# A change to a kernel

A Trainium2 kernel in Tile for eight cores. Each change is traced through the code before it is run; then its result is given, and at the end why.

## The inputs

From the reference program:

~~~python
kernel_name = 'mk_seq_preln_d2_jaxref_r8_d79041'
~~~

The reference program's inputs, by name, type and shape, before any split over the cores:

~~~text
L0_attn_x: bfloat16 [1, 2048, 128]
L0_attn_Wq: bfloat16 [128, 128]
L0_attn_Wk: bfloat16 [128, 128]
L0_attn_Wv: bfloat16 [128, 128]
L0_attn_Wo: bfloat16 [128, 128]
L0_ffn_router_w: bfloat16 [8, 128]
L0_ffn_gate_w: bfloat16 [8, 352, 128]
L0_ffn_up_w: bfloat16 [8, 352, 128]
L0_ffn_down_w: bfloat16 [8, 128, 352]
L1_attn_w_qkv: bfloat16 [128, 3072]
L1_attn_w_conv: bfloat16 [16, 1, 13, 1]
L1_attn_w_fc: bfloat16 [1024, 128]
L1_attn_b_fc: bfloat16 [128]
L1_ffn_gate_w: bfloat16 [8, 128]
L1_ffn_wg: bfloat16 [8, 64, 128]
L1_ffn_wu: bfloat16 [8, 64, 128]
L1_ffn_wd: bfloat16 [8, 128, 64]
L1_ffn_sg: bfloat16 [64, 128]
L1_ffn_su: bfloat16 [64, 128]
L1_ffn_sd: bfloat16 [128, 64]
~~~

## The kernel

This version passes the check below. Parts that the changes do not touch are left out, as marked.

~~~python
import numpy as np
import ml_dtypes
import concourse.bass as bass
from concourse import mybir
BF = mybir.dt.bfloat16
FH = mybir.dt.float16
F32 = mybir.dt.float32
ACT = mybir.ActivationFunctionType
ALU = mybir.AluOpType
AX = mybir.AxisListType
LNEXP = "natural_log_exp_and_others"
GROUPS = [list(range(8))]
CORES = ("core_a", "core_b", "hbm")
NEG = -30000.0
def input_shard_spec():
    return {
        "L0_ffn_gate_w": (CORES, None, None),
        "L0_ffn_up_w": (CORES, None, None),
        "L0_ffn_down_w": (CORES, None, None),
        "L1_attn_w_fc": (CORES, None),
        "L1_ffn_wg": (CORES, None, None),
        "L1_ffn_wu": (CORES, None, None),
        "L1_ffn_wd": (CORES, None, None),
    }
def _slopes():
    return np.power(2.0, -8.0 * np.linspace(0.0, 1.0, 16)).astype(np.float32)
def _tables():
# ... lines 28 to 31 left out
    kc[..., 5] = 1.0
    pos = (128 * np.arange(3)[None, :] + np.arange(128)[:, None] - 192).astype(np.float32)
    al = -pos[:, :, None] * sl[None, None, :]
    hi = al.astype(b).astype(np.float32)
    mid = (al - hi).astype(b).astype(np.float32)
    lo = (al - hi - mid).astype(b).astype(np.float32)
    kc[..., 1], kc[..., 2], kc[..., 3] = hi, mid, lo
    i = np.arange(128)
    a, j = i[:, None] % 32, np.arange(32)[None, :]
    msk = np.concatenate([np.where(j >= a, 0.0, NEG), np.where(j < a, 0.0, NEG)], axis=1)
    k, q = i[:, None], i[None, :]
    tri = np.concatenate([np.where(k >= q, 0.0, NEG), np.where(k < q, 0.0, NEG)], axis=1)
    win = np.concatenate([np.where(k >= q, 2.0, 0.0), np.where(k < q, 2.0, 0.0)], axis=1)
    cb = np.concatenate([kc.reshape(128, 384), msk, tri], axis=1)
    selm = np.zeros((128, 2, 16), np.float32)
    for r in range(6):
# ... lines 48 to 56 left out
    for p in range(8):
        for m in range(128):
# ... lines 59 to 61 left out
            if side == 1 and p < 7 and row < 6:
                rs[p, row, 1, m] = 1.0
    ch = np.concatenate([win, selm.reshape(128, 32)], axis=1)
    return cb, ch, vt, rs.reshape(8, 16, 256)
def kernel(tc, ins, outs):
    nc = tc.nc
    out = outs[0]
    V, S, G, T = nc.vector, nc.scalar, nc.gpsimd, nc.tensor
# ... lines 70 to 74 left out
    vpad = nc.dram_tensor("vpad_scratch", [2368], FH)
    ET = mybir.EngineType
    with tc.sbuf_pool(name="sb", bufs=1) as sb, tc.psum_pool(name="ps", bufs=1) as pp, tc.manual_schedule(
        engines={ET.PE, ET.Activation, ET.DVE, ET.Pool}
    ):
        def ps(shape, dt=F32, tag="ps", bufs=6, name="pst"):
            return pp.tile(shape, dt, tag=tag, bufs=bufs, name=name)
        def acc(shape, dt=F32, name="acc"):
            return pp.tile(shape, dt, tag="acc", bufs=2, name=name)
        def st(shape, dt, name):
            return sb.tile(shape, dt, name=name)
        def rt(shape, dt, tag, bufs):
            return sb.tile(shape, dt, name=tag, tag=tag, bufs=bufs)
        def mm(o, l, r, start=True, stop=True):
            T.matmul(o, lhsT=l, rhs=r, start=start, stop=stop, skip_group_check=True)
        pid = nc.sync.partition_id()
        pidg = G.partition_id()
        x3 = st([128, 3, 128], BF, "x3")
        xin = ins["L0_attn_x"]
        wl0 = st([128, 4, 128], BF, "wl0")
        for i, n in enumerate(("Wq", "Wk", "Wv")):
            S.dma_start(out=wl0[:, i, :], in_=ins["L0_attn_" + n][:, :])
        cb = st([128, 704], BF, "cb")
        S.dma_start(out=cb[:], in_=cb_d[:, :])
        nc.sync.dma_start(out=x3[:, 0:2, :], in_=xin[0, bass.ds(pid * 256, 256), :].rearrange("(t p) c -> p t c", p=128))
        nc.sync.dma_start(out=x3[:, 2, :], in_=xin[0, bass.ds((pid * 256 + 256) % 2048, 128), :])
        kconst = cb[:, 0:384].rearrange("p (c h e) -> p c h e", c=3, h=16)
# ... lines 102 to 116 left out
        nc.sync.dma_start(out=vt[:], in_=vt_d[bass.ds(pid, 1), :, :].rearrange("o p t -> (o p) t"))
        nc.sync.dma_start(out=wl0[:, 3, :], in_=ins["L0_attn_Wo"][:, :])
        qkvw = st([128, 3, 128], BF, "qkvw")
        nc.sync.dma_start(
# ... lines 121 to 138 left out
        nc.sync.dma_start(out=rselh[:], in_=rs_d[bass.ds(pid, 1), :, :].rearrange("o p t -> (o p) t"))
        bfc = st([128, 128], BF, "bfc")
        nc.sync.dma_start(out=bfc[:], in_=ins["L1_attn_b_fc"][:].unsqueeze(0).broadcast_to((128, 128)))
        S.preload_act_table_set(LNEXP)
        identf = st([128, 128], F32, "identf")
        G.memset(identf[:], 1.0)
        G.affine_select(out=identf[:], in_=identf[:], pattern=[[1, 128]], compare_op=ALU.is_equal, fill=0.0, base=0, channel_multiplier=-1)
        ident = st([128, 128], BF, "ident")
        V.tensor_copy(ident[:], identf[:])
        zer = st([128, 512], BF, "zer")
        V.memset(zer[:], 0.0)
        cen_t = st([128, 128], BF, "cen")
        V.tensor_scalar(cen_t[:], identf[:], -1.0 / 128, None, op0=ALU.add)
        cen = cen_t[:]
        identh = st([128, 128], FH, "identh")
        V.tensor_copy(identh[:], identf[:])
        mT = st([128, 256], BF, "mT")
        V.memset(mT[:], 0.0)
        mhalf = st([128, 1], F32, "mhalf")
        V.memset(mhalf[:], -0.5)
        epsc = st([128, 1], F32, "epsc")
        V.memset(epsc[:], 1e-5)
        qk = st([128, 3, 32, 32], BF, "qk")
        qp = qk[:, :, 0:16, :]
        kp = qk[:, :, 16:32, :]
        V.memset(qk[:, 0:2, 0:16, 24:32], 0.0)
        V.memset(qk[:, 0:2, 0:16, 25:29], 1.0)
        vaug = st([128, 3, 16, 17], FH, "vaug")
        V.memset(vaug[:, :, :, 16:17], 1.0)
        onesh = st([128, 4, 64], FH, "onesh")
        th = st([128, 16, 12], FH, "th")
# ... lines 170 to 184 left out
        for t in range(13):
            if t == 6:
                G.tensor_scalar(vph[:, t : t + 1], wcv[:, 12 - t : 13 - t], 1.0, None, op0=ALU.add)
            else:
                G.tensor_copy(vph[:, t : t + 1], wcv[:, 12 - t : 13 - t])
        nc.sync.dma_start(out=vpad[0:127].unsqueeze(0), in_=vz[0:1, 0:127])
        nc.sync.dma_start(out=vpad[127:2367].rearrange("(h n) -> h n", h=16), in_=vph[:, 0:140])
        band = st([128, 16, 140], FH, "band")
# ... lines 193 to 222 left out
        ) as cc:
            def allgather(k, dst, src):
                inc = cc.remote_dma_broadcast_einops(dst[:], src[:], remote_sem=cc.sems[k], repeat="R p f -> S p R f")
                cc.wait_inc(cc.sems[k], inc, acquire=[dst[:]])
            def run(tasks):
                for t in tasks:
                    t()
            def warm(n, t=None):
                w_ = ps([128, 512], name="warm") if t is None else t
                w2 = w_[:] if len(w_.shape) == 2 else w_[:].rearrange("p a b -> p (a b)")
                for _ in range(n):
                    mm(w2, ident[:, 0 : w_.shape[0]], zer[:, 0 : w2.shape[1]])
            qkvT = st([128, 3, 128], BF, "qkvT")
            fown = st([128, 2, 128], FH, "fown")
            shT = st([128, 2, 128], BF, "shT")
            rwT = st([128, 16], F32, "rwT")
            rwb = st([128, 16], BF, "rwb")
            wr0 = st([128, 8], F32, "wr0")
            xTf = st([128, 256], F32, "xTf")
            woT = st([128, 128], F32, "woT")
            bt = {}
            def b_gu_t(t, n):
                tp = ps([128, 352], BF, name="tp")
                for j in range(4):
                    T.transpose(tp[:, 88 * j : 88 * j + 88], t[:, j, :], ident[0:88, 0:88])
                bt[n] = tp
            def b_gu_c(n, o):
                S.copy(wa_own[:, o : o + 352], bt[n][:])
            def b_down_t():
                tp = ps([128, 3, 128], BF, name="tp")
                for j in range(3):
                    m = 96 if j == 2 else 128
                    T.transpose(tp[0:m, j, :], down_own[:, 128 * j : 128 * j + m], ident[:])
                bt["d"] = tp
            def b_down_c():
                tp = bt["d"]
                S.copy(wa_own[:, 704:960], tp[:, 0:2, :].rearrange("p a b -> p (a b)"))
                S.copy(wa_own[0:96, 960:1088], tp[0:96, 2, :])
                allgather(0, wa, wa_own)
            def b_qkvT():
                tp = ps([128, 4, 128], BF, name="tp")
                for i in range(3):
                    T.transpose(tp[:, i, :], qkvw[:, i, :], ident[:])
                T.transpose(tp[:, 3, :], wl0[:, 3, :], ident[:])
                S.copy(qkvT[:], tp[:, 0:3, :])
                S.copy(woT[:], tp[:, 3, :])
            def b_m():
                for hp in range(2):
                    m_ps = ps([128, 256], name="m_ps")
                    r = slice(64 * hp, 64 * hp + 64)
                    mm(m_ps[:, 0:128], qkvT[r, 0, :], qkvT[r, 1, :], start=True)
                    mm(m_ps[:, 128:256], qkvT[r, 1, :], qkvT[r, 0, :], start=False)
                    S.activation(wb_own[:, 256 * hp : 256 * hp + 256], m_ps[:], ACT.Copy, scale=0.125)
                allgather(1, wb, wb_own)
            def b_f():
                for hp in range(2):
                    f_ps = ps([128, 128], name="f_ps")
                    r = slice(64 * hp, 64 * hp + 64)
                    mm(f_ps[:], qkvT[r, 2, :], wfc[r, :])
                    S.copy(fown[:, hp, :], f_ps[:])
            def b_wc():
                tp = ps([128, 4, 128], BF, name="tp")
                T.transpose(tp[:, 0, :], f1w[:], ident[:])
                T.transpose(tp[:, 1, :], shw[:], ident[:])
                T.transpose(tp[0:64, 2, :], wds[:, 0, :], ident[:])
                T.transpose(tp[64:128, 2, :], wds[:, 0, :], ident[:])
                T.transpose(tp[0:64, 3, :], wds[:, 1, :], ident[:])
                f1T = st([128, 256], BF, "f1T")
                S.copy(f1T[:], tp[:, 0:2, :].rearrange("p a b -> p (a b)"))
                S.copy(wc_own[:, 128:256], tp[:, 2, :])
                S.copy(shT[0:64, 1, :], tp[0:64, 3, :])
                bt["f1T"] = f1T
            def b_wc2():
                f1T = bt["f1T"]
                c_ps = ps([128, 256], name="cen_ps")
                mm(c_ps[:], cen, f1T[:])
                S.copy(wc_own[:, 0:128], c_ps[:, 0:128])
                S.copy(shT[:, 0, :], c_ps[:, 128:256])
                allgather(2, wc, wc_own)
            def b_rw():
                tp = ps([128, 16], BF, name="tp")
                T.transpose(tp[:], rw[:], ident[0:16, 0:16])
                S.copy(rwb[:], tp[:])
            def b_rw2():
                c_ps = ps([128, 16], name="rw_ps")
                mm(c_ps[:], cen, rwb[:])
                S.copy(rwT[:], c_ps[:])
                o_ps = ps([128, 8], name="wr_ps")
                mm(o_ps[:], wof[:], rwT[:, 0:8])
                S.copy(wr0[:], o_ps[:])
                S.copy(xTf[:], xTb[:, 0:2, :].rearrange("p a b -> p (a b)"))
            def b_th():
                th_ps = ps([128, 16, 12], name="th_ps")
                mm(th_ps[:, :, 0:6], rselh[:, 0:128], band[0:16, :, 128:134])
                mm(th_ps[:, :, 6:12], rselh[:, 128:256], band[0:16, :, 122:128])
                for g in range(4):
                    S.copy(th[32 * g : 32 * g + 32, 4 * g : 4 * g + 4, :], th_ps[32 * g : 32 * g + 32, 4 * g : 4 * g + 4, :])
            def ln_stats(a, name):
                mv = st([128, 2], F32, name + "_mv")
                bs = st([128, 6], F32, name + "_bs")
                V.bn_stats(bs[:], a)
                V.bn_aggr(mv[:], bs[:])
                ve = st([128, 1], F32, name + "_ve")
                V.tensor_scalar(ve[:], mv[:, 1:2], 1e-5, None, op0=ALU.add)
                rstd = st([128, 1], F32, name + "_rstd")
                G.tensor_tensor(rstd[:], ve[:], mhalf[:], op=ALU.pow)
                return mv, rstd
            warm(6)
            G.tensor_copy(wof[:], wl0[:, 3, :])
            w_ps = ps([128, 384], BF, name="w_ps")
            for i in range(3):
                T.transpose(w_ps[:, 128 * i : 128 * i + 128], wl0[:, i, :], ident[:])
            wT = st([128, 384], BF, "wT")
            V.tensor_copy(wT[:], w_ps[:])
            wc_ps = ps([128, 384], name="wc_ps")
            mm(wc_ps[:], cen, wT[:])
            wch = st([128, 384], BF, "wch")
            S.copy(wch[:], wc_ps[:])
            x_ps = ps([128, 3, 128], BF, name="x_ps")
            for c in range(3):
                T.transpose(x_ps[:, c, :], x3[:, c, :], ident[:])
            xTb = st([128, 3, 128], BF, "xTb")
            V.tensor_copy(xTb[:], x_ps[:])
            wcl = st([128, 384], BF, "wcl")
            V.tensor_tensor(wcl[:], wc_ps[:], wch[:], op=ALU.subtract)
            mv0 = st([128, 3, 2], F32, "mv0")
            for c in range(3):
                bs = st([128, 6], F32, f"bs0_{c}")
                V.bn_stats(bs[:], x3[:, c, :])
                V.bn_aggr(mv0[:, c, :], bs[:])
            thr = st([128, 3], F32, "thr")
            V.tensor_scalar(thr[:], mv0[:, :, 1], 1e-5, 1e-12, op0=ALU.add, op1=ALU.mult)
            V.tensor_scalar(qk[:, 2, 16:32, 28], qk[:, 2, 16:32, 24], vt[:, 1:2], None, op0=ALU.mult)
            r_pss = []
            for c in range(3):
                r_ps = ps([128, 48, 8], name="r_ps")
                r_pss.append(r_ps)
            for w_, st_ in ((wch, True), (wcl, False)):
                for c in range(3):
                    mm(r_pss[c][:].rearrange("p a b -> p (a b)"), xTb[:, c, :], w_[:], start=st_, stop=not st_)
            kT = st([128, 4, 3, 128], BF, "kT")
            qT1 = st([128, 2, 4, 128], BF, "qT1")
            qT2 = st([128, 2, 4, 128], BF, "qT2")
            sq, ss, sc, qh = [st([128, 3, 32, 8], F32, "sq"), st([128, 3, 32], F32, "ss"), st([128, 3, 32], F32, "sc"), st([128, 3, 32, 8], F32, "qh")]
            def tr4(src, dst, eng):
                tp = ps([128, 4, 128], BF, name="tp")
                for g in range(4):
                    T.transpose(tp[:, g, :], src[:, 4 * g : 4 * g + 4, :], ident[:])
                (S.copy if eng is S else V.tensor_copy)(dst, tp[:])
            b_gu_t(gown, "g")
            b_gu_t(uown, "u")
            warm(4)
            for c in range(3):
                S.activation(sq[:, c], r_pss[c][:, 0:32, :], ACT.Square)
            b_gu_c("g", 0)
            b_gu_c("u", 352)
            b_down_t()
            warm(4)
            def q_ss(c):
                V.tensor_reduce(ss[:, c], sq[:, c], axis=AX.X, op=ALU.add)
                V.tensor_scalar(ss[:, c], ss[:, c], thr[:, c : c + 1], None, op0=ALU.max)
            def q_sc(lo, hi):
                S.activation(sc[:, lo:hi], ss[:, lo:hi], ACT.Ln)
                S.activation(sc[:, lo:hi], sc[:, lo:hi], ACT.Exp, scale=-0.5)
            def q_qh(c):
                V.tensor_tensor(qh[:, c], r_pss[c][:, 0:32, :], sc[:, c].unsqueeze(2).broadcast_to((128, 32, 8)), op=ALU.mult)
                S.copy(qk[:, c, :, 0:8], qh[:, c])
            def q_lo(c):
                G.tensor_copy(kp[:, c, :, 8:16], qk[:, c, 16:32, 0:8])
                if c < 2:
                    G.tensor_copy(qp[:, c, :, 16:24], qk[:, c, 0:16, 0:8])
                V.tensor_tensor(kp[:, c, :, 16:24], qh[:, c, 16:32, :], kp[:, c, :, 0:8], op=ALU.subtract)
                if c < 2:
                    V.tensor_tensor(qp[:, c, :, 8:16], qh[:, c, 0:16, :], qp[:, c, :, 0:8], op=ALU.subtract)
            ln0 = st([128, 3], F32, "ln0")
            rstd0 = st([128, 3], F32, "rstd0")
            q_ss(0)
            q_ss(1)
            q_sc(0, 2)
            q_qh(0)
            q_qh(1)
            q_ss(2)
            S.activation(ln0[:], mv0[:, :, 1], ACT.Ln, bias=epsc[:])
            S.activation(rstd0[:], ln0[:], ACT.Exp, scale=-0.5)
            q_lo(0)
            q_lo(1)
            q_sc(2, 3)
            tr4(kp[:, 0], kT[:, :, 0, :], S)
            tr4(qp[:, 0], qT1[:, 0], V)
            tr4(kp[:, 1], kT[:, :, 1, :], V)
            q_qh(2)
            for c in range(3):
                S.activation(vaug[:, c, :, 0:8], r_pss[c][:, 32:48, :], ACT.Copy, scale=rstd0[:, c : c + 1])
            q_lo(2)
            for c in range(3):
                V.scalar_tensor_tensor(vaug[:, c, :, 8:16], in0=r_pss[c][:, 32:48, :], scalar=rstd0[:, c : c + 1], in1=vaug[:, c, :, 0:8], op0=ALU.mult, op1=ALU.subtract)
            b_down_c()
            nm = st([128, 2, 16], F32, "nm")
            mts = {}
            def max_mm(c, g2, hp):
                tiles = mts[c, g2, hp] = []
                for hh in (2 * hp, 2 * hp + 1):
                    s_ps = ps([128, 2, 160], name="s_ps")
                    edge = bass.AP(tensor=s_ps[:].tensor, offset=s_ps[:].offset, ap=[s_ps[:].ap[0], [160, 2], [128, 2], [1, 32]])
                    mm(edge, ident[:], msk64.unsqueeze(1).broadcast_to((128, 2, 2, 32)), stop=False)
                    tiles.append((hh, s_ps))
                for gi in range(2):
                    g = 2 * g2 + gi
                    for I in range(4):
                        for hh, s_ps in tiles:
                            r = slice(32 * hh, 32 * hh + 32)
                            keys = kT[r, g, c : c + 2, :].rearrange("p a b -> p (a b)")
                            T.matmul(
                                s_ps[32 * I : 32 * I + 32, gi, :], lhsT=qT1[r, c, g, 32 * I : 32 * I + 32], rhs=keys[:, 32 * I : 32 * I + 160],
                                start=False, stop=(gi == 1), skip_group_check=True, tile_position=(32 * hh, 32 * I),
                            )
            def max_red(c, g2, hp):
                for hh, s_ps in mts[c, g2, hp]:
                    h0 = 8 * g2 + hh
                    V.tensor_reduce(nm[:, c, h0 : h0 + 5 : 4], s_ps[:], axis=AX.X, op=ALU.max, negate=True)
            def max_fin(c, g2):
                v_ = slice(8 * g2, 8 * g2 + 8)
                V.tensor_copy(qp[:, c, v_, 24], nm[:, c, v_])
                V.tensor_tensor(qp[:, c, v_, 29], nm[:, c, v_], qp[:, c, v_, 24], op=ALU.subtract)
            def tr2(c, g2, eng):
                tp = ps([128, 2, 128], BF, name="tp")
                for k in range(2):
                    g = 2 * g2 + k
                    T.transpose(tp[:, k, :], qp[:, c, 4 * g : 4 * g + 4, :], ident[:])
                (S.copy if eng is S else V.tensor_copy)(qT2[:, c, 2 * g2 : 2 * g2 + 2, :], tp[:])
            o_pss = [acc([128, 16, 17], name=f"o_ps{c}") for c in range(2)]
            pend = []
            vms = []
            def vmask(n):
                for _ in range(n):
                    pT, pe = vms.pop(0)
                    V.tensor_tensor(pT[:], pe[:], win.unsqueeze(1).broadcast_to((128, 2, 2, 128)), op=ALU.min)
            def st_pair(c, g2, hp, engs=None):
                tiles = []
                late = g2 == 1 or hp == 1
                for hh in (2 * hp, 2 * hp + 1):
                    s_ps = ps([128, 2, 2, 128], name="st_ps")
                    if not late:
                        mm(s_ps[:], ident[:], tri.unsqueeze(1).broadcast_to((128, 2, 2, 128)), stop=False)
                    tiles.append((hh, s_ps))
                for gi in range(2):
                    g = 2 * g2 + gi
                    for seg in range(2):
                        for hh, s_ps in tiles:
                            r = slice(32 * hh, 32 * hh + 32)
                            mm(s_ps[:, gi, seg, :], kT[r, g, c + seg, :], qT2[r, c, g, :], start=(late and gi == 0 and seg == 0), stop=(gi == 1))
                for k, (hh, s_ps) in enumerate(tiles):
                    pT = rt([128, 2, 2, 128], FH, "pT", 12)
                    if late:
                        pe = rt([128, 2, 2, 128], FH, "pe", 5) if g2 == 1 else rt([128, 2, 2, 128], F32, "pe32", 4)
                        S.activation(pe[:], s_ps[:], ACT.Exp)
                    else:
                        S.activation(pT[:], s_ps[:], ACT.Exp)
                    eng = (engs or (G, V))[k] if g2 == 1 else G
                    if not late:
                        pass
                    elif eng is G:
                        G.affine_select(out=pT[:, :, 0, :], in_=pe[:, :, 0, :], pattern=[[0, 2], [-1, 128]], compare_op=ALU.is_ge, fill=0.0, base=0, channel_multiplier=1)
                        G.affine_select(out=pT[:, :, 1, :], in_=pe[:, :, 1, :], pattern=[[0, 2], [1, 128]], compare_op=ALU.is_ge, fill=0.0, base=-1, channel_multiplier=-1)
                    else:
                        vms.append((pT, pe))
                    pend.append((c, g2, hh, pT))
            seen = set()
            def pv(n):
                for _ in range(n):
                    c, g2, hh, pT = pend.pop(0)
                    for gi in range(2):
                        h = 4 * (2 * g2 + gi) + hh
                        for seg in range(2):
                            mm(o_pss[c][:, h, :], pT[:, gi, seg, :], vaug[:, c + seg, h, :], start=c not in seen, stop=True)
                            seen.add(c)
            def mx(c, g2, hp):
                max_mm(c, g2, hp)
                max_red(c, g2, hp)
            mx(0, 0, 0)
            tr4(kp[:, 2], kT[:, :, 2, :], S)
            mx(0, 0, 1)
            max_fin(0, 0)
            tr4(qp[:, 1], qT1[:, 1], S)
            mx(0, 1, 0)
            tr2(0, 0, S)
            mx(0, 1, 1)
            max_fin(0, 1)
            st_pair(0, 0, 0)
            tr2(0, 1, V)
            mx(1, 0, 0)
            st_pair(0, 0, 1)
            mx(1, 0, 1)
            max_fin(1, 0)
            st_pair(0, 1, 0)
            b_rw()
            tr2(1, 0, V)
            mx(1, 1, 0)
            st_pair(0, 1, 1)
            vmask(1)
            mx(1, 1, 1)
            max_fin(1, 1)
            pv(2)
            st_pair(1, 0, 0)
            vmask(1)
            tr2(1, 1, V)
            b_rw2()
            pv(2)
            st_pair(1, 0, 1)
            pv(4)
            x1 = st([128, 2, 128], F32, "x1")
            xn2 = st([128, 2, 128], BF, "xn2")
            xb = st([128, 2, 128], BF, "xb")
            msk = st([128, 2, 8], BF, "msk")
            def post(c):
                o_ps = o_pss[c]
                cs = slice(128 * c, 128 * c + 128)
                rden = st([128, 16], F32, f"rden{c}")
                V.reciprocal(rden[:], o_ps[:, :, 16])
                oh = st([128, 16, 8], F32, f"oh{c}")
                S.copy(oh[:], o_ps[:, :, 0:8])
                of = st([128, 16, 8], F32, f"of{c}")
                V.tensor_tensor(of[:], oh[:], o_ps[:, :, 8:16], op=ALU.add)
                V.tensor_tensor(of[:], of[:], rden[:].unsqueeze(2).broadcast_to((128, 16, 8)), op=ALU.mult)
                yield
                oT_ps = ps([128, 128], name="oT_ps")
                warm(12, oT_ps)
                T.transpose(oT_ps[:], of[:].rearrange("p a b -> p (a b)"), identf[:])
                oT = st([128, 128], F32, f"oT{c}")
                V.tensor_copy(oT[:], oT_ps[:])
                yield
                l_ps = ps([128, 8], name="l_ps")
                mm(l_ps[:], xTf[:, cs], rwT[:, 0:8], stop=False)
                a_ps = ps([128, 128], name="a_ps")
                warm(4, a_ps)
                mm(a_ps[:], oT[:], woT[:])
                mm(l_ps[:], oT[:], wr0[:], start=False)
                V.tensor_tensor(x1[:, c, :], a_ps[:], x3[:, c, :], op=ALU.add)
                mv, rstd = ln_stats(x1[:, c, :], f"ln2{c}")
                lmax = st([128, 1], F32, f"lmax{c}")
                V.tensor_reduce(lmax[:], l_ps[:], axis=AX.X, op=ALU.max)
                V.tensor_scalar(msk[:, c, :], l_ps[:], lmax[:], None, op0=ALU.is_equal)
                yield
                mT_ps = ps([8, 128], BF, name="mT_ps")
                T.transpose(mT_ps[:], msk[:, c, :], ident[:])
                V.tensor_copy(mT[0:8, cs], mT_ps[:])
                V.tensor_scalar(xn2[:, c, :], x1[:, c, :], mv[:, 0:1], rstd[:], op0=ALU.subtract, op1=ALU.mult)
                yield
                t_ps = ps([128, 128], BF, name="t_ps")
                T.transpose(t_ps[:], xn2[:, c, :], ident[:])
                V.tensor_copy(xb[:, c, :], t_ps[:])
                yield
            p0 = post(0)
            next(p0)
            st_pair(1, 1, 0)
            next(p0)
            b_qkvT()
            vmask(1)
            next(p0)
            st_pair(1, 1, 1)
            b_m()
            pv(4)
            next(p0)
            vmask(1)
            pv(2)
            next(p0)
            b_wc()
            pv(2)
            b_f()
            b_wc2()
            xm = st([128, 2, 8, 128], BF, "xm")
            xmm = st([128, 2, 8, 128], BF, "xmm")
            y_pss = []
            quads = []
            for e4 in range(2):
                quads.append(([(e, j) for e in (4 * e4, 4 * e4 + 1) for j in range(2)], 128))
                quads.append(([(e, j) for e in (4 * e4 + 2, 4 * e4 + 3) for j in range(2)], 128))
                quads.append(([(e, 2) for e in range(4 * e4, 4 * e4 + 4)], 96))
            work = [(c, u, m) for c in range(2) for u, m in quads]
            gs, hbs = {}, {}
            def gmm(i):
                c, units, m = work[i]
                g_ps = ps([128, 4, 128], name="g_ps")
                for k, (e, j) in enumerate(units):
                    mm(g_ps[0:m, k, :], wa[:, e, 128 * j : 128 * j + m], xb[:, c, :], start=(k == 0))
                sg = rt([128, 4, 128], BF, "sg", 4)
                S.activation(sg[0:m], g_ps[0:m], ACT.Silu)
                gs[i] = sg
            def umm(i):
                c, units, m = work[i]
                u_ps = ps([128, 4, 128], name="u_ps")
                for k, (e, j) in enumerate(units):
                    mm(u_ps[0:m, k, :], wa[:, e, 352 + 128 * j : 352 + 128 * j + m], xm[:, c, e, :], start=(k == 0))
                hb = rt([128, 4, 128], BF, "hb", 5)
                V.tensor_tensor(hb[0:m], u_ps[0:m], gs[i][0:m], op=ALU.mult)
                hbs[i] = hb
            def down(i):
                c, units, m = work[i]
                if i % 6 == 0:
                    y_pss.append(acc([128, 128], name="y_ps"))
                for k, (e, j) in enumerate(units):
                    mm(
                        y_pss[c][:], hbs[i][0:m, k, :], wa[0:m, e, 704 + 128 * j : 832 + 128 * j],
                        start=(i % 6 == 0 and k == 0), stop=(i % 6 == 5 and k == 3),
                    )
            def xmask(c, e4):
                b_ps = ps([128, 4, 128], name="b_ps")
                for k in range(4):
                    mm(b_ps[:, k, :], sel0[:, 4 * e4 + k, :], mT[:, 128 * c : 128 * c + 128], start=(k == 0))
                S.copy(xmm[:, c, 4 * e4 : 4 * e4 + 4, :], b_ps[:])
            def xmul(c, e4):
                v_ = slice(4 * e4, 4 * e4 + 4)
                V.tensor_tensor(xm[:, c, v_, :], xmm[:, c, v_, :], xb[:, c, :].unsqueeze(1).broadcast_to((128, 4, 128)), op=ALU.mult)
            p1 = post(1)
            next(p1)
            S.preload_act_table(ACT.Silu)
            next(p1)
            next(p1)
            xmask(0, 0)
            xmask(0, 1)
            warm(2)
            gmm(0)
            next(p1)
            xmul(0, 0)
            gmm(1)
            next(p1)
            xmul(0, 1)
            umm(0)
# ... lines 651 to 669 left out
            def post2a(c):
                V.tensor_tensor(x2[:, c, :], y_pss[c][:], x1[:, c, :], op=ALU.add)
                sts.append(ln_stats(x2[:, c, :], f"l1{c}"))
            def post2b(c):
                mv, rstd = sts[c]
                V.tensor_scalar(xna[:, c, 0:128], x2[:, c, :], mv[:, 0:1], rstd[:], op0=ALU.subtract, op1=ALU.mult)
            for i in range(4, 12):
                gmm(i)
# ... lines 678 to 692 left out
            wt = acc([128, 512], name="wt")
            warm(6, wt)
            mm(e_ps[:], xna[:, 0, 0:128], selm[:, 0:16], start=True, stop=False)
            mm(e_ps[:], xna[:, 1, 0:128], selm[:, 16:32], start=False, stop=True)
            V.tensor_copy(xe_own[:], e_ps[:])
            allgather(3, xT, xe_own)
            G.tensor_tensor(x2b[:], x2[:], bfc[:].unsqueeze(1).broadcast_to((128, 2, 128)), op=ALU.add)
            xt_ps = ps([128, 2, 128], FH, name="xt_ps")
            xr_ps = ps([128, 2, 128], name="xr_ps")
# ... lines 702 to 705 left out
            S.copy(xrT[:], xr_ps[:])
            warm(4, wt)
            xl = xT[:, :, 12:16]
            ko_ps = ps([128, 2, 32], name="ko_ps")
            for hp in range(2):
                mm(ko_ps[:, hp, :], wb_own[:, 256 * hp + 128 : 256 * hp + 256], xl)
            xlc = st([128, 32], FH, "xlc")
            V.tensor_copy(xlc[:].rearrange("p (a b) -> p a b", a=8), xl)
# ... lines 714 to 723 left out
            KT = st([128, 16, 32], FH, "KT")
# ... lines 725 to 729 left out
            QT = st([128, 512], FH, "QT")
            S.copy(QT[:], q_ps[:].rearrange("p a b -> p (a b)"))
            KTf = KT[:].rearrange("p a b -> p (a b)")
            s2o = ps([64, 32], name="s2o")
            for hp in range(2):
                mm(s2o[32 * hp : 32 * hp + 32, :], xlc[:], ko[:, hp, :])
            s2 = ps([128, 4, 32], name="s2")
            for hh in range(4):
# ... lines 738 to 741 left out
            def s1_mm(c):
                s1 = ps([128, 16, 32], name="s1")
                mm(s1[:].rearrange("p a b -> p (a b)"), xrT[:, c, :], KTf)
                s1s[c] = s1
            def s1_max(c):
                m1 = st([128, 16], F32, f"m1_{c}")
                V.tensor_reduce(m1[:], s1s[c][:], axis=AX.X, op=ALU.max)
                d1s[c] = m1
            def s1_sub(c):
                t1 = st([128, 16, 32], F32, f"t1_{c}")
                V.tensor_tensor(t1[:], s1s[c][:], d1s[c][:].unsqueeze(2).broadcast_to((128, 16, 32)), op=ALU.subtract)
                t1s[c] = t1
            def s1_nmax(c):
                m1 = st([128, 16], F32, f"m1_{c}")
                V.tensor_reduce(m1[:], s1s[c][:], axis=AX.X, op=ALU.max, negate=True)
                d1s[c] = (m1, st([128, 16, 32], F32, f"t1_{c}"), st([128, 16], F32, f"d1c_{c}"))
            def s1_expa(c, lo, hi):
                m1, t1, d1_ = d1s[c]
                for h in range(lo, hi):
                    S.activation(t1[:, h, :], s1s[c][:, h, :], ACT.Exp, bias=m1[:, h : h + 1], accum_out=d1_[:, h : h + 1])
            def s1_nrm(c):
                m1, t1, d1_ = d1s[c]
                V.reciprocal(d1_[:], d1_[:])
                G.tensor_tensor(a1[:, c], t1[:], d1_[:].unsqueeze(2).broadcast_to((128, 16, 32)), op=ALU.mult)
            def s1_exp(c):
                S.activation(t1s[c][:], t1s[c][:], ACT.Exp)
            def s1_sum(c):
                d1_ = st([128, 16], F32, f"d1c_{c}")
                V.tensor_reduce(d1_[:], t1s[c][:], axis=AX.X, op=ALU.add)
                V.reciprocal(d1_[:], d1_[:])
                G.tensor_tensor(a1[:, c], t1s[c][:], d1_[:].unsqueeze(2).broadcast_to((128, 16, 32)), op=ALU.mult)
            th1 = st([128, 4, 32], F32, "th1")
            a1h = st([128, 4, 32], FH, "a1h")
            def sh_mm():
                s1 = ps([128, 4, 32], name="s1h")
                for g in range(4):
                    mm(s1[32 * g : 32 * g + 32].rearrange("p a b -> p (a b)"), xh[:].rearrange("p a b -> p (a b)"), KTf[:, 128 * g : 128 * g + 128])
                s1s[2] = s1
            def sh_max():
                m1 = st([128, 4], F32, "m1_2")
                V.tensor_reduce(m1[:], s1s[2][:], axis=AX.X, op=ALU.max)
                d1s[2] = m1
            def sh_exp():
                V.tensor_tensor(th1[:], s1s[2][:], d1s[2][:].unsqueeze(2).broadcast_to((128, 4, 32)), op=ALU.subtract)
                S.activation(th1[:], th1[:], ACT.Exp)
            def sh_sum():
                d1_ = st([128, 4], F32, "d1c_2")
                V.tensor_reduce(d1_[:], th1[:], axis=AX.X, op=ALU.add)
                d1s[2] = d1_
            def sh_nrm():
                V.reciprocal(d1s[2][:], d1s[2][:])
                G.tensor_tensor(a1h[:], th1[:], d1s[2][:].unsqueeze(2).broadcast_to((128, 4, 32)), op=ALU.mult)
            nm3 = st([128, 4], F32, "nm3")
            p3 = st([128, 4, 256], FH, "p3")
            p3T = st([128, 2, 512], FH, "p3T")
            s3s = []
            def s3_mm():
                for g2 in range(2):
                    s3 = ps([128, 2, 256], name="s3")
                    for k in range(2):
                        g = 2 * g2 + k
                        mm(s3[:, k, :], QT[:, 128 * g : 128 * g + 128], xnT[:])
                    s3s.append(s3)
            def s3_max(g2):
                V.tensor_reduce(nm3[:, 2 * g2 : 2 * g2 + 2], s3s[g2][:], axis=AX.X, op=ALU.max, negate=True)
                for k in range(2):
                    g = 2 * g2 + k
                    S.activation(p3[:, g, :], s3s[g2][:, k, :], ACT.Exp, bias=nm3[:, g : g + 1])
            def s3_tr(g2):
                tp = ps([128, 2, 256], FH, name="tp")
                for c in range(2):
                    for k in range(2):
                        T.transpose(tp[:, c, 128 * k : 128 * k + 128], p3[:, 2 * g2 + k, 128 * c : 128 * c + 128], identh[:])
                S.copy(p3T[:, :, 256 * g2 : 256 * g2 + 256], tp[:])
            def s3_u(g2):
                u3 = ps([128, 2, 130], name="u3")
                for s_ in range(2):
                    for c in range(2):
                        mm(u3[:, s_, :], p3T[:, c, 256 * g2 + 128 * s_ : 256 * g2 + 128 * s_ + 128], xna[:, c, 0:130], start=(s_ == 0 and c == 0), stop=(c == 1))
                for k in range(2):
                    S.copy(a2a_oh[:, 4 * g2 + k : 4 * g2 + k + 3 : 2, 0:130], u3[64 * k : 64 * k + 64])
            def s3_mx():
                mm_ps = ps([64, 4, 2], name="mm_ps")
                mm(mm_ps[:, :, 0], identf[:, 0:64], nm3[:])
                mm(mm_ps[:, :, 1], identf[:, 64:128], nm3[:])
                S.copy(a2a_own[:, :, 65], mm_ps[:].rearrange("p a b -> p (a b)"))
            def s3_send():
                inc = cc.remote_dma_broadcast_einops(a2a[:], a2a_own[:], remote_sem=cc.sems[4], rearrange="R p S f -> S p R f")
                cc.wait_inc(cc.sems[4], inc, acquire=[a2a[:]])
            s3_mm()
            s1_mm(0)
            nmo = st([64, 1], F32, "nmo")
            V.tensor_reduce(nmo[:], s2o[:], axis=AX.X, op=ALU.max, negate=True)
            eo = st([64, 32], F32, "eo")
            so = st([64, 1], F32, "so")
            S.activation(eo[:], s2o[:], ACT.Exp, bias=nmo[:], accum_out=so[:])
            m2 = st([128, 4], F32, "m2")
            V.tensor_reduce(m2[:], s2[:], axis=AX.X, op=ALU.max)
            e2t = st([128, 4, 32], F32, "e2t")
            e2h = st([128, 4, 32], FH, "e2h")
            V.tensor_tensor(e2t[:], s2[:], m2[:].unsqueeze(2).broadcast_to((128, 4, 32)), op=ALU.subtract)
            S.activation(e2t[:], e2t[:], ACT.Exp)
            ro = st([64, 1], F32, "ro")
            V.reciprocal(ro[:], so[:])
            for hp in range(2):
                r = slice(32 * hp, 32 * hp + 32)
                V.tensor_scalar(abd[r, r], eo[r, :], ro[r, 0:1], None, op0=ALU.mult)
            at_ps = ps([64, 64], name="at_ps")
            T.transpose(at_ps[:], abd[:], identf[0:64, 0:64])
# ... lines 851 to 854 left out
            sm2 = st([128, 4], F32, "sm2")
            V.tensor_reduce(sm2[:], e2t[:], axis=AX.X, op=ALU.add)
            V.reciprocal(sm2[:], sm2[:])
            V.tensor_tensor(e2h[:], e2t[:], sm2[:].unsqueeze(2).broadcast_to((128, 4, 32)), op=ALU.mult)
# ... lines 859 to 869 left out
            def pinv():
                X = st([64, 128], F32, "X0")
                V.tensor_scalar(X[:, 64:128], abd[:], cinv[:, 0:1], None, op0=ALU.mult)
                V.tensor_scalar(X[:, 0:64], y0_ps[:], cinv[:, 0:1], -4.0, op0=ALU.mult, op1=ALU.mult)
                for it in range(6):
# ... lines 875 to 880 left out
                    B = st([64, 128], F32, f"B_{it}")
# ... lines 882 to 884 left out
                    D = st([64, 128], F32, f"D_{it}")
# ... lines 886 to 889 left out
                    X = Xn
# ... lines 891 to 893 left out
            def conv_main(g2):
                c_ps = ps([128, 2, 256], name="c_ps")
                c_pss.append(c_ps)
                for gi in range(2):
                    for hh in range(4):
                        h = 4 * (2 * g2 + gi) + hh
                        o_ = c_ps[32 * hh : 32 * hh + 32, gi, :]
                        mm(o_[:, 0:134], a1[:, 0, h, :], band[:, h, 6:140], start=(gi == 0), stop=False)
                        mm(o_[:, 122:256], a1[:, 1, h, :], band[:, h, 0:134], start=False, stop=False)
            def conv_halo(g2):
                for gi in range(2):
                    for hh in range(4):
                        h = 4 * (2 * g2 + gi) + hh
                        o_ = c_pss[g2][32 * hh : 32 * hh + 32, gi, :]
                        mm(o_[:, 0:6], a1h[:, hh, :], th[:, h, 0:6], start=False, stop=False)
                        mm(o_[:, 250:256], a1h[:, hh, :], th[:, h, 6:12], start=False, stop=(gi == 1))
                (V.tensor_copy if g2 else S.copy)(acT[:, 2 * g2 : 2 * g2 + 2, :], c_pss[g2][:])
# ... lines 911 to 914 left out
            def comb_w():
                mx = st([64, 1], F32, "mx")
                V.tensor_reduce(mx[:], a2a[:, :, 65], axis=AX.X, op=ALU.min)
                S.activation(wr[:], a2a[:, :, 65], ACT.Exp, bias=mx[:], scale=-1.0)
                G.tensor_tensor(dw[:], identf[0:64, 0:64].unsqueeze(1).broadcast_to((64, 8, 64)), wr[:].unsqueeze(2).broadcast_to((64, 8, 64)), op=ALU.mult)
            def comb(lo, hi):
                if lo == 0:
                    ucs.append(ps([64, 129], name="uc"))
                for r_ in range(lo, hi):
                    mm(ucs[0][:], dw[:, r_, :], a2a_h[:, r_, 0:129], start=(r_ == 0), stop=(r_ == 7))
            def comb_u():
                rl = st([64, 1], F32, "rl")
                V.reciprocal(rl[:], ucs[0][:, 128:129])
                V.tensor_scalar(un[:], ucs[0][:, 0:128], rl[:, 0:1], None, op0=ALU.mult)
            L = lambda f, *a: (lambda: f(*a))
            W = lambda n: L(warm, n, wt)
            xxT = acc([128, 256], name="xxT")
            yas = []
            def xxi(c):
                mm(xxT[:, 128 * c : 128 * c + 128], x2b[:, c, :], identf[:], start=(c == 0), stop=False)
            def yai(c, k):
                if k == 0:
                    yas.append(ps([128, 128], name="ya_ps"))
                mm(yas[c][:], perm[:, k, c, :], x2b[:, k, :], start=(k == 0), stop=False)
# ... lines 939 to 973 left out
            def ya(c):
                for r_ in range(8):
                    mm(yas[c][:], aT[:, r_ // 2, c, :], gall[:, r_, :], start=False, stop=(r_ == 7))
# ... lines 977 to 1071 left out
~~~

## The check

Each version is built for the chip and then run in the instruction-level simulator with its race detector on. The run must end, and the outputs must be finite and agree with the reference within bounds. A version can fail by a data race, a semaphore race, a deadlock, NaN or inf, wrong values, a read of memory that it has not written, or a refusal by the build. The simulator fills memory that was never written with NaN and refuses most reads of bytes that still belong to an earlier tile. Tile gives a tile its slot at its first write; tiles of one tag take their slots in the order in which the code first writes them, while other ready work may be reordered; a deadlock over slots is found when the kernel is built.

## Change 1, to the kernel above

~~~diff
--- before.py
+++ after.py
@@ -89,6 +89,8 @@
             T.matmul(o, lhsT=l, rhs=r, start=start, stop=stop, skip_group_check=True)
         pid = nc.sync.partition_id()
         pidg = G.partition_id()
+        zer = st([128, 512], BF, "zer")
+        V.memset(zer[:], 0.0)
         x3 = st([128, 3, 128], BF, "x3")
         xin = ins["L0_attn_x"]
         wl0 = st([128, 4, 128], BF, "wl0")
@@ -145,8 +147,6 @@
         G.affine_select(out=identf[:], in_=identf[:], pattern=[[1, 128]], compare_op=ALU.is_equal, fill=0.0, base=0, channel_multiplier=-1)
         ident = st([128, 128], BF, "ident")
         V.tensor_copy(ident[:], identf[:])
-        zer = st([128, 512], BF, "zer")
-        V.memset(zer[:], 0.0)
         cen_t = st([128, 128], BF, "cen")
         V.tensor_scalar(cen_t[:], identf[:], -1.0 / 128, None, op0=ALU.add)
         cen = cen_t[:]
@@ -231,7 +231,7 @@
                 w_ = ps([128, 512], name="warm") if t is None else t
                 w2 = w_[:] if len(w_.shape) == 2 else w_[:].rearrange("p a b -> p (a b)")
                 for _ in range(n):
-                    mm(w2, ident[:, 0 : w_.shape[0]], zer[:, 0 : w2.shape[1]])
+                    mm(w2, zer[:, 0 : w_.shape[0]], zer[:, 0 : w2.shape[1]])
             qkvT = st([128, 3, 128], BF, "qkvT")
             fown = st([128, 2, 128], FH, "fown")
             shT = st([128, 2, 128], BF, "shT")
@@ -260,12 +260,14 @@
                 S.copy(wa_own[0:96, 960:1088], tp[0:96, 2, :])
                 allgather(0, wa, wa_own)
             def b_qkvT():
-                tp = ps([128, 4, 128], BF, name="tp")
+                tp = ps([128, 3, 128], BF, name="tp")
                 for i in range(3):
                     T.transpose(tp[:, i, :], qkvw[:, i, :], ident[:])
-                T.transpose(tp[:, 3, :], wl0[:, 3, :], ident[:])
-                S.copy(qkvT[:], tp[:, 0:3, :])
-                S.copy(woT[:], tp[:, 3, :])
+                S.copy(qkvT[:], tp[:])
+            def b_wo():
+                tp = ps([128, 128], BF, name="tp")
+                T.transpose(tp[:], wl0[:, 3, :], ident[:])
+                S.copy(woT[:], tp[:])
             def b_m():
                 for hp in range(2):
                     m_ps = ps([128, 256], name="m_ps")
@@ -307,6 +309,7 @@
                 c_ps = ps([128, 16], name="rw_ps")
                 mm(c_ps[:], cen, rwb[:])
                 S.copy(rwT[:], c_ps[:])
+            def b_rw3():
                 o_ps = ps([128, 8], name="wr_ps")
                 mm(o_ps[:], wof[:], rwT[:, 0:8])
                 S.copy(wr0[:], o_ps[:])
@@ -327,7 +330,7 @@
                 rstd = st([128, 1], F32, name + "_rstd")
                 G.tensor_tensor(rstd[:], ve[:], mhalf[:], op=ALU.pow)
                 return mv, rstd
-            warm(6)
+            warm(8)
             G.tensor_copy(wof[:], wl0[:, 3, :])
             w_ps = ps([128, 384], BF, name="w_ps")
             for i in range(3):
@@ -346,12 +349,14 @@
             wcl = st([128, 384], BF, "wcl")
             V.tensor_tensor(wcl[:], wc_ps[:], wch[:], op=ALU.subtract)
             mv0 = st([128, 3, 2], F32, "mv0")
-            for c in range(3):
+            thr = st([128, 3], F32, "thr")
+            def q_st(c):
                 bs = st([128, 6], F32, f"bs0_{c}")
                 V.bn_stats(bs[:], x3[:, c, :])
                 V.bn_aggr(mv0[:, c, :], bs[:])
-            thr = st([128, 3], F32, "thr")
-            V.tensor_scalar(thr[:], mv0[:, :, 1], 1e-5, 1e-12, op0=ALU.add, op1=ALU.mult)
+            q_st(0)
+            q_st(1)
+            V.tensor_scalar(thr[:, 0:2], mv0[:, 0:2, 1], 1e-5, 1e-12, op0=ALU.add, op1=ALU.mult)
             V.tensor_scalar(qk[:, 2, 16:32, 28], qk[:, 2, 16:32, 24], vt[:, 1:2], None, op0=ALU.mult)
             r_pss = []
             for c in range(3):
@@ -378,9 +383,9 @@
             b_gu_c("u", 352)
             b_down_t()
             warm(4)
-            def q_ss(c):
-                V.tensor_reduce(ss[:, c], sq[:, c], axis=AX.X, op=ALU.add)
-                V.tensor_scalar(ss[:, c], ss[:, c], thr[:, c : c + 1], None, op0=ALU.max)
+            def q_ss(lo, hi):
+                V.tensor_reduce(ss[:, lo:hi], sq[:, lo:hi], axis=AX.X, op=ALU.add)
+                V.tensor_tensor(ss[:, lo:hi], ss[:, lo:hi], thr[:, lo:hi].unsqueeze(2).broadcast_to((128, hi - lo, 32)), op=ALU.max)
             def q_sc(lo, hi):
                 S.activation(sc[:, lo:hi], ss[:, lo:hi], ACT.Ln)
                 S.activation(sc[:, lo:hi], sc[:, lo:hi], ACT.Exp, scale=-0.5)
@@ -396,27 +401,36 @@
                     V.tensor_tensor(qp[:, c, :, 8:16], qh[:, c, 0:16, :], qp[:, c, :, 0:8], op=ALU.subtract)
             ln0 = st([128, 3], F32, "ln0")
             rstd0 = st([128, 3], F32, "rstd0")
-            q_ss(0)
-            q_ss(1)
+            def vlo(c):
+                V.scalar_tensor_tensor(vaug[:, c, :, 8:16], in0=r_pss[c][:, 32:48, :], scalar=rstd0[:, c : c + 1], in1=vaug[:, c, :, 0:8], op0=ALU.mult, op1=ALU.subtract)
+            def vhi(c):
+                S.activation(vaug[:, c, :, 0:8], r_pss[c][:, 32:48, :], ACT.Copy, scale=rstd0[:, c : c + 1])
+            q_ss(0, 2)
+            q_st(2)
+            V.tensor_scalar(thr[:, 2:3], mv0[:, 2:3, 1], 1e-5, 1e-12, op0=ALU.add, op1=ALU.mult)
+            S.activation(ln0[:], mv0[:, :, 1], ACT.Ln, bias=epsc[:])
+            S.activation(rstd0[:], ln0[:], ACT.Exp, scale=-0.5)
             q_sc(0, 2)
             q_qh(0)
             q_qh(1)
-            q_ss(2)
-            S.activation(ln0[:], mv0[:, :, 1], ACT.Ln, bias=epsc[:])
-            S.activation(rstd0[:], ln0[:], ACT.Exp, scale=-0.5)
+            q_ss(2, 3)
             q_lo(0)
+            vhi(0)
             q_lo(1)
+            vhi(1)
             q_sc(2, 3)
+            b_down_c()
             tr4(kp[:, 0], kT[:, :, 0, :], S)
             tr4(qp[:, 0], qT1[:, 0], V)
             tr4(kp[:, 1], kT[:, :, 1, :], V)
+            b_rw()
+            vlo(0)
+            vlo(1)
             q_qh(2)
-            for c in range(3):
-                S.activation(vaug[:, c, :, 0:8], r_pss[c][:, 32:48, :], ACT.Copy, scale=rstd0[:, c : c + 1])
+            vhi(2)
             q_lo(2)
-            for c in range(3):
-                V.scalar_tensor_tensor(vaug[:, c, :, 8:16], in0=r_pss[c][:, 32:48, :], scalar=rstd0[:, c : c + 1], in1=vaug[:, c, :, 0:8], op0=ALU.mult, op1=ALU.subtract)
-            b_down_c()
+            vlo(2)
+            warm(2)
             nm = st([128, 2, 16], F32, "nm")
             mts = {}
             def max_mm(c, g2, hp):
@@ -457,14 +471,20 @@
                 for _ in range(n):
                     pT, pe = vms.pop(0)
                     V.tensor_tensor(pT[:], pe[:], win.unsqueeze(1).broadcast_to((128, 2, 2, 128)), op=ALU.min)
-            def st_pair(c, g2, hp, engs=None):
-                tiles = []
+            sts0 = {}
+            def st_a(c, g2, hp):
+                tiles = sts0[c, g2, hp] = []
                 late = g2 == 1 or hp == 1
                 for hh in (2 * hp, 2 * hp + 1):
                     s_ps = ps([128, 2, 2, 128], name="st_ps")
                     if not late:
                         mm(s_ps[:], ident[:], tri.unsqueeze(1).broadcast_to((128, 2, 2, 128)), stop=False)
                     tiles.append((hh, s_ps))
+            def st_pair(c, g2, hp, engs=None):
+                late = g2 == 1 or hp == 1
+                if (c, g2, hp) not in sts0:
+                    st_a(c, g2, hp)
+                tiles = sts0[c, g2, hp]
                 for gi in range(2):
                     g = 2 * g2 + gi
                     for seg in range(2):
@@ -499,37 +519,47 @@
             def mx(c, g2, hp):
                 max_mm(c, g2, hp)
                 max_red(c, g2, hp)
+            WO = lambda n: warm(n, o_pss[1])
             mx(0, 0, 0)
-            tr4(kp[:, 2], kT[:, :, 2, :], S)
+            WO(2)
             mx(0, 0, 1)
             max_fin(0, 0)
+            tr4(kp[:, 2], kT[:, :, 2, :], S)
             tr4(qp[:, 1], qT1[:, 1], S)
             mx(0, 1, 0)
+            WO(2)
+            st_a(0, 0, 0)
             tr2(0, 0, S)
+            st_pair(0, 0, 0)
             mx(0, 1, 1)
             max_fin(0, 1)
-            st_pair(0, 0, 0)
+            b_rw2()
+            b_wo()
+            st_pair(0, 0, 1)
+            WO(2)
             tr2(0, 1, V)
             mx(1, 0, 0)
-            st_pair(0, 0, 1)
+            st_pair(0, 1, 0)
+            WO(2)
             mx(1, 0, 1)
             max_fin(1, 0)
-            st_pair(0, 1, 0)
-            b_rw()
+            b_rw3()
+            st_pair(0, 1, 1)
+            vmask(1)
+            pv(2)
+            WO(2)
             tr2(1, 0, V)
             mx(1, 1, 0)
-            st_pair(0, 1, 1)
             vmask(1)
+            st_a(1, 0, 0)
+            st_pair(1, 0, 0)
             mx(1, 1, 1)
             max_fin(1, 1)
             pv(2)
-            st_pair(1, 0, 0)
-            vmask(1)
-            tr2(1, 1, V)
-            b_rw2()
-            pv(2)
+            WO(2)
             st_pair(1, 0, 1)
             pv(4)
+            WO(2)
             x1 = st([128, 2, 128], F32, "x1")
             xn2 = st([128, 2, 128], BF, "xn2")
             xb = st([128, 2, 128], BF, "xb")
@@ -546,7 +576,7 @@
                 V.tensor_tensor(of[:], of[:], rden[:].unsqueeze(2).broadcast_to((128, 16, 8)), op=ALU.mult)
                 yield
                 oT_ps = ps([128, 128], name="oT_ps")
-                warm(12, oT_ps)
+                warm(2, oT_ps)
                 T.transpose(oT_ps[:], of[:].rearrange("p a b -> p (a b)"), identf[:])
                 oT = st([128, 128], F32, f"oT{c}")
                 V.tensor_copy(oT[:], oT_ps[:])
@@ -554,7 +584,6 @@
                 l_ps = ps([128, 8], name="l_ps")
                 mm(l_ps[:], xTf[:, cs], rwT[:, 0:8], stop=False)
                 a_ps = ps([128, 128], name="a_ps")
-                warm(4, a_ps)
                 mm(a_ps[:], oT[:], woT[:])
                 mm(l_ps[:], oT[:], wr0[:], start=False)
                 V.tensor_tensor(x1[:, c, :], a_ps[:], x3[:, c, :], op=ALU.add)
@@ -574,20 +603,21 @@
                 yield
             p0 = post(0)
             next(p0)
+            tr2(1, 1, V)
             st_pair(1, 1, 0)
             next(p0)
-            b_qkvT()
-            vmask(1)
-            next(p0)
             st_pair(1, 1, 1)
-            b_m()
             pv(4)
             next(p0)
             vmask(1)
+            b_qkvT()
+            next(p0)
             pv(2)
+            vmask(1)
+            b_wc()
             next(p0)
-            b_wc()
             pv(2)
+            b_m()
             b_f()
             b_wc2()
             xm = st([128, 2, 8, 128], BF, "xm")
~~~

### Trace

1. The diff, in order.
 - `zer` and its `V.memset` move to the top.
 - `warm` takes `zer` as lhsT in place of `ident`.
 - `b_qkvT` loses the Wo transpose; a new `b_wo` does it and writes `woT`.
 - `b_rw2` is split; `b_rw3` writes `wr0` and `xTf`.
 - `warm(6)` becomes `warm(8)`.
 - `q_st(c)` replaces the statistics loop; `thr` is written as columns 0:2, then 2:3.
 - `q_ss(lo, hi)` uses a broadcast `tensor_tensor`.
 - `vlo`/`vhi` are interleaved with `q_lo`; `b_down_c` and `b_rw` come earlier.
 - `st_a` is split out of `st_pair`, with dict `sts0`.
 - `WO(n)` warms on `o_pss[1]` (tag `acc`, 2 slots). The max/st/pv sequence is reordered.
 - In `post`, `warm(12, oT_ps)` becomes 2 and `warm(4, a_ps)` goes.
 - `tr2(1,1)`, `b_qkvT`, `b_wc` and `b_m` move around `post(0)`.

2. `warm`. `mm(w2, zer[:, 0 : w_.shape[0]], zer[:, 0 : w2.shape[1]])`: `zer` is [128, 512] BF, written by `V.memset(zer[:], 0.0)` before any warm. Every tile passed has 128 partitions and at most 512 columns. Both operands are SBUF bf16 and the output is fp32 PSUM. The product is zero, as before. No `zer` read precedes the memset in printed lines.

3. Statistics. `q_st(0)` and `q_st(1)` fill `mv0[:, 0:2, :]`; `thr[:, 0:2]` reads just those. `q_ss(0, 2)` reduces `sq[:, 0:2]`, shape [128,2,32,8], to [128,2,32], and takes the max with `thr[:, 0:2]` broadcast to (128,2,32). Both inputs are SBUF from partition 0. Is column 2 read too soon? `q_st(2)` and the `thr[:, 2:3]` write come before `S.activation(ln0[:], mv0[:, :, 1], ...)` and before `q_ss(2, 3)`, whose broadcast is (128,1,32). All three columns exist by then. The values equal the old per-partition max with the same threshold.

4. V halves. `vhi(0)`, `vhi(1)` follow the `rstd0` Exp. `vlo(0)`, `vlo(1)` come after them, and `vhi(2)` precedes `vlo(2)`. Each `vlo` has one PSUM input (`r_pss[c]`) and one SBUF input, legal for VectorE, which the Trainium skill limits to one PSUM tensor. The ones column `vaug[..., 16:17]` is untouched. All `vaug` writes stand before the first `pv`.

5. PSUM slots early on, tag `ps`, 6 slots. `r_pss` holds 3 until `vlo(0)`; gate and up transposes make 5, a warm tile 6. That is unchanged up to `b_down_t`, by which point `b_gu_c` has issued copies that free two. Now `b_down_c` releases its tile before the `tr4` calls. Then tr4 x3 and `b_rw` take one slot each, and each one's copy out is issued directly after its transposes. At every program point the unconsumed tiles are at most 3 plus 1. Can a copy wait on a later transpose? S runs `b_down_c`, tr4 kp0, `b_rw`; V runs tr4 qp0, kp1: PE traces the same order, so no cycle arises.

6. `b_down_c` earlier moves `allgather(0, wa, wa_own)` ahead of `q_lo(2)`. Its source is written by the S copies, all issued by then (`b_gu_c` for 0:704, this function for the rest). The first printed reader of `wa` is `gmm`, far later. The sequence of gathers is still 0, 1, 2: `b_m` precedes `b_wc2`. Each core sends before it waits for this gather, and the data it sends depends only on local work.

7. Max and score order. `mx(0,*,*)` reads `qT1[:,0]` and kT segments 0,1: the three early tr4 calls write these. `tr4(kp[:,2])` and `tr4(qp[:,1])` come before `mx(1,0,0)`. `max_fin(0,0)` now precedes `tr4(qp[:,1])`, but it writes only c=0 columns 24 and 29, and `qT1[:,0]` was already transposed from the unmodified columns. `max_fin(1,0)` comes after `tr4(qp[:,1])`, which keeps its old contents.
 Each `st_pair` needs its `tr2`:
 - (0,0): `max_fin(0,0)`, `tr2(0,0)`, `st_pair(0,0,0)`, later `st_pair(0,0,1)`.
 - (0,1): `max_fin(0,1)`, `tr2(0,1)`, then both pairs.
 - (1,0): `max_fin(1,0)`, `tr2(1,0)`, then both pairs.
 - (1,1): `max_fin(1,1)`, `tr2(1,1)` after the first `next(p0)`, then both pairs.

 All are in order.

8. `st_a`. For (0,0,0) and (1,0,0) `late` is False, so the tri matmul starts each bank, and `st_pair` finds the key and adds with `start=False`. Between them `tr2(0,0)` uses a different tile, and two live tiles never share a bank, so the bits set by the tri matmul survive. Other keys call `st_a` inside `st_pair`; their late tiles begin with `start=(late and gi == 0 and seg == 0)`. Slots: 2 tiles for the max, 2 for `st_a`, 1 for `tr2`: five of six. No tile is orphaned.

9. `pend` and `vms` by count. Indices 0..7 are c=0, 8..15 are c=1, two per pair. The first `pv(2)`, after `st_pair(0,1,1)`, pops 0,1; the next pops 2,3; `pv(4)` pops 4..7. V-masked entries are 5, 7, 13, 15. Two `vmask(1)` calls stand before that `pv(4)`, covering 5 and 7. Then `pv(4)` pops 8..11 (affine-selected or directly exponentiated); `vmask(1)` covers 13 before `pv(2)` pops 12,13; `vmask(1)` covers 15 before the last `pv(2)`. Four appended, four popped. pT has 12 slots for 16 tiles: 8 are released before index 12 is written. `pe` has 5 for 8: four were read by selects or vmasks before (1,1). `pe32` has 4 for 4.

10. Does `WO` erase sums in `o_pss[1]`? `warm` uses `start=True`, overwriting all 272 columns with zero. The last `WO(2)` follows `pv(4)` popping 4..7, all c=0. The first c=1 pop is after `st_pair(1,1,1)`. There `start=c not in seen` is True, clearing the bank's bits; the following heads find clear bits and overwrite, and later segments add on their own columns. PE writes land in issue order by the Trainium skill's PSUM page. So the zeros never mix with, or destroy, real sums. No other engine reads that bank until `post(1)`.

11. `acc` slots. Now `o_pss[1]` is first written before `o_pss[0]`; the tag has two slots, so both fit. `y_ps` tiles come after `next(p1)` has issued all reads of both accumulators, whichever slot they take. No slot cycle follows from the swapped order.

12. `post(0)`. c=0 has all 8 entries accumulated before `next(p0)`. The second stage's `warm(2, oT_ps)` is overwritten by the transpose; `a_ps` now begins with `mm(a_ps[:], oT[:], woT[:])`, default `start=True`, so the removed warm leaves nothing unwritten. `l_ps` lives in another bank between its two matmuls. `woT` comes from `b_wo`, `rwT` from `b_rw2`, `wr0` and `xTf` from `b_rw3`; all are traced before the third `next(p0)`. `b_rw2` reads `rwb` from the earlier `b_rw`; `b_rw3` reads `rwT` and `wof`. Five `next(p0)` calls match five yields, so `xb[:, 0, :]` is written before `gmm(0)`.

13. Side work. `b_qkvT` writes `qkvT` before `b_m` and `b_f`; `tp` is now [128,3,128], same as the destination. `b_wc` precedes `b_wc2`, so `bt["f1T"]` exists. `b_wo` transposes BF to BF, then copies to F32. The left-out loads of `rw` and `qkvw` are unseen; they are traced before these functions.

14. Weighing. No step found a fault. The riskiest new access is `WO` on a live accumulator, closed by `pv` reaching c=1 only after the last `WO(2)` and by `start=c not in seen`. Next is the `vmask`/`pv` reordering, closed by the counts. The forecast is a pass, with residual doubt over slot allocation in the swapped `acc` order and over the earlier gather.

Verdict before the run: it passes the check (chance of passing: 87 in 100).

### Result

The version passed the check.

## Why change 1 passed

A near version read memory that it had not written, or went out of bounds:

~~~text
concourse.bass_interp.WorkerFailure: Worker process crashed during simulation: 1 (exit code 1), 2 (exit code 1), 3 (exit code 1), 4 (exit code 1), 5 (exit code 1), 6 (exit code 1), 7 (exit code 1), 8 (exit code 1)
Worker 1 raised RuntimeError: Attempt to read data for sbuf tensor woT_244 (id: 65) accessed memory that's uninitialized
(The other workers' errors are in this exception's `raised`, and on stderr.)
~~~

From that version to this one:

~~~diff
--- before.py
+++ after.py
@@ -261,10 +261,12 @@
                 allgather(0, wa, wa_own)
             def b_qkvT():
-                tp = ps([128, 4, 128], BF, name="tp")
+                tp = ps([128, 3, 128], BF, name="tp")
                 for i in range(3):
                     T.transpose(tp[:, i, :], qkvw[:, i, :], ident[:])
-                T.transpose(tp[:, 3, :], wl0[:, 3, :], ident[:])
-                S.copy(qkvT[:], tp[:, 0:3, :])
-                S.copy(woT[:], tp[:, 3, :])
+                S.copy(qkvT[:], tp[:])
+            def b_wo():
+                tp = ps([128, 128], BF, name="tp")
+                T.transpose(tp[:], wl0[:, 3, :], ident[:])
+                S.copy(woT[:], tp[:])
             def b_m():
                 for hp in range(2):
@@ -533,4 +535,5 @@
             max_fin(0, 1)
             b_rw2()
+            b_wo()
             st_pair(0, 0, 1)
             WO(2)
~~~

`woT` is where the near version of this change broke. `post(0)` reads it in its third stage, `mm(a_ps[:], oT[:], woT[:])`, reached by the third `next(p0)`. The change moves `b_qkvT()` behind that third call and the `vmask(1)` after it: from the second call on, the order is now `next(p0)`, `st_pair(1, 1, 1)`, `pv(4)`, `next(p0)`, `vmask(1)`, `b_qkvT()`. In the starting kernel `b_qkvT()` stood after the second `next(p0)` and before the third, so its `S.copy(woT[:], tp[:, 3, :])` came ahead of the reader.

The near version still had that copy inside `b_qkvT`, and no `b_wo`. Its matmul on `woT` was therefore traced before any write of it. Tile orders a read behind writes that the code issues earlier; a later write cannot feed it. The message names the tensor: `woT_244`, "accessed memory that's uninitialized".

The passing version takes the copy out into `b_wo` and calls `b_wo()` after `b_rw2()`, before `st_pair(0, 0, 1)` and long before `post(0)`. Its sources, `wl0[:, 3, :]` and `ident`, are loaded and built in the opening lines. `qkvT`, left in `b_qkvT`, is first read in `b_m` and `b_f`, both later. The rule comes from the code's order and the message.

The trace in hindsight. The forecast was right. Step 12 decided it: it names `woT` from `b_wo`, traced before the third `next(p0)`.

Step 5 is false at "At every program point the unconsumed tiles are at most 3 plus 1": after `b_gu_t` twice, three `r_pss` and two transposes are unconsumed, with a warm tile as sixth, as the step itself counted.

Step 6 is false at "this function for the rest": the last copy writes only `wa_own[0:96, 960:1088]`, so no printed copy writes rows 96 to 127 of those columns, which `src[:]` sends too. That they are written rests on left-out lines and on the pass.

Step 7 is wrong to say that `max_fin(0,0)` "now precedes" `tr4(qp[:,1])`: it did so in the starting kernel as well. What now follows it is `tr4(kp[:, 2], ...)`, which reads none of the columns that it writes.

Step 9's statement "8 are released before index 12 is written" holds: `pv(2)`, `pv(2)`, `pv(4)` precede `st_pair(1, 1, 0)`.

Step 13 rests on left-out loads of `rw` and `qkvw`. The pass settles the doubt over slot allocation in the swapped `acc` order when the kernel is built, and the doubt over the earlier gather in the simulator only; a chip was not run.

To carry over. When a helper that fills several tiles is moved later, check each tile's first reader separately, including readers inside generator stages, and split off any write whose reader now comes first.
